# A change to a kernel

A Trainium2 kernel in raw Bass. Each change is traced through the code before it is run; then its result is given, and at the end why.

## The inputs

From the reference program:

~~~python
kernel_name = 'mk_flamingo_gated_d1_seqx_r4_180e52'
~~~

The reference program's inputs, by name, type and shape:

~~~text
x: float32 [8, 512, 256]
ctx_768: float32 [8, 512, 192]
g_xattn: float32 [1]
g_ffn: float32 [1]
L0_xattn_Wq: float32 [256, 256]
L0_xattn_Wk: float32 [256, 192]
L0_xattn_Wv: float32 [256, 192]
L0_xattn_Wo: float32 [256, 256]
L0_xattn_bo: float32 [256]
L0_ffn_router_ln_scale: float32 [256]
L0_ffn_router_ln_bias: float32 [256]
L0_ffn_router_w: float32 [8, 256]
L0_ffn_router_b: float32 [8]
L0_ffn_expert_ln_scale: float32 [8, 256]
L0_ffn_expert_ln_bias: float32 [8, 256]
L0_ffn_w1: float32 [8, 1024, 256]
L0_ffn_b1: float32 [8, 1024]
L0_ffn_w2: float32 [8, 256, 1024]
L0_ffn_b2: float32 [8, 256]
~~~

## The kernel

This version passes the check below. Parts that the changes do not touch are left out, as marked.

~~~python
from contextlib import ExitStack
import concourse.bass as bass
from concourse import mybir
ALU = mybir.AluOpType
ACT = mybir.ActivationFunctionType
AX = mybir.AxisListType
F32 = mybir.dt.float32
F16 = mybir.dt.float16
I32 = mybir.dt.int32
P = 128
W_SCALE = 64.0
LN_EPS, LN2_EPS = 1e-5, 1e-6
FAR_BELOW = -3.0e38
# ... lines 14 to 16 left out
def build(nc, x, ctxT, g_xattn, g_ffn, WqT, WkT, WvT, WoT, bo, rls, rlb, rwT, rb, els, elb, w1T, b1, w2T, b2, out):
    B, S, D = x.shape
    DKV = ctxT.shape[1]
    E, _, H = w1T.shape
    HEADS, HD = 4, D // 4
    T = B * S
    NT_TOK = S // P
    DC = D // P
    KVP = DKV // 2
    HC = H // P
    NT = (2 * T) // TILE + E - 1
    REGION = T + TILE
# ... lines 29 to 40 left out
    def bc(ap1, n):
        return ap1.rearrange("(a d) -> a d", a=1).to_broadcast([n, ap1.shape[0]])
    with ExitStack() as stack:
        def sb(name, shape, dt=F32):
            return stack.enter_context(nc.sbuf_tensor(name, shape, dt))
# ... lines 46 to 51 left out
        def take(n_bytes, dt=F32):
            at = used[0]
            used[0] += n_bytes
            assert used[0] <= E * HC * D * 4
            v = arena[:, at // 4:(at + n_bytes) // 4]
# ... lines 57 to 106 left out
        before = sb("before", [P, P], F16)
# ... lines 108 to 112 left out
        rbias = sb("rbias", [P, E])
# ... lines 114 to 120 left out
        code = sb("code", [P, NT_TOK, E])
        code_i = sb("code_i", [P, NT_TOK, E], I32)
        region_i, region_f = sb("region_i", [P, E], I32), sb("region_f", [P, E])
        base = sb("base", [P, E])
        tok_i, tok_f = sb("tok_i", [P, T // P], I32), sb("tok_f", [P, T // P])
        pad_i = sb("pad_i", [P, 2], I32)
        pad_rows = sb("pad_rows", [P, 2, ROW])
        logit, logit2 = sb("logit", [P, NT_TOK, E]), sb("logit2", [P, NT_TOK, E])
        hot1, hot2 = sb("hot1", [P, NT_TOK, E]), sb("hot2", [P, NT_TOK, E])
        hot16 = sb("hot16", [P, NT_TOK, E], F16)
        tmp8 = sb("tmp8", [P, NT_TOK, E])
        top = sb("top", [P, 8, NT_TOK])
        place = sb("place", [P, NT_TOK, E])
        slot_f, slot_i = sb("slot_f", [P, 2, NT_TOK]), sb("slot_i", [P, 2, NT_TOK], I32)
        tile_i, tile_f = sb("tile_i", [P, NT], I32), sb("tile_f", [P, NT])
        cnt_i, cnt_f = sb("cnt_i", [P, E], I32), sb("cnt_f", [P, E])
        cum, one8 = sb("cum", [P, E]), sb("one8", [P, E])
        past, past_n = sb("past", [P, NT, E]), sb("past_n", [P, NT, E])
        tab = sb("tab", [P, 4, NT])
        tile_expert, tile_row = sb("tile_expert", [P, NT], I32), sb("tile_row", [P, NT], I32)
        pad_at = sb("pad_at", [P, E], I32)
        psum = stack.enter_context(nc.psum_tensor("psum", [P, 8, 512], F32))
        bank_s = [psum[:, i, :] for i in (0, 1)]
        bank_t = [psum[:, i, :] for i in (2, 3)]
        bank_o = [psum[:, i, :] for i in (4, 5)]
        bank_m = [psum[:, i, :] for i in (6, 7)]
        bank_h = [psum[:, i, :] for i in (0, 1, 2, 3)]
        bank_y = [psum[:, i, :] for i in (4, 5)]
        bank_z = psum[:, 6, :]
        small_in = sem("small_in")
        wqkvo_in = [sem(f"wqkvo_in{i}") for i in range(2)]
        x_loaded, ctx_loaded, xres_loaded = sem("x_loaded"), sem("ctx_loaded"), sem("xres_loaded")
        stage_in = [sem(f"stage_in{i}") for i in range(2)]
        const_pool, const_dve = sem("const_pool"), sem("const_dve")
        gates_done, gates_tanh, rbias_mm, rbias_done = sem("gates_done"), sem("gates_tanh"), sem("rbias_mm"), sem("rbias_done")
        wqkvo_hi, wqkvo_lo = sem("wqkvo_hi"), sem("wqkvo_lo")
        ln_stats, ln_done, ln_step = sem("ln_stats"), sem("ln_done"), sem("ln_step")
        ctx_hi_done, ctx_lo_done = sem("ctx_hi_done"), sem("ctx_lo_done")
        res_ready = sem("res_ready")
        side_mm, side_hi, side_done = sem("side_mm"), sem("side_hi"), sem("side_done")
        turned_hi, turned_copied, turned_lo = sem("turned_hi"), sem("turned_copied"), sem("turned_lo")
        score_mm, max_done, exp_done = sem("score_mm"), sem("max_done"), sem("exp_done")
        pT_mm, pT_hi_done, pT_lo_done, pv_mm = sem("pT_mm"), sem("pT_hi_done"), sem("pT_lo_done"), sem("pv_mm")
        on_done, q_placed, k_placed = sem("on_done"), sem("q_placed"), sem("k_placed")
        x_scale_ready, z_scale_ready = sem("x_scale_ready"), sem("z_scale_ready")
        x2_stored = sem("x2_stored")
        z_stats = sem("z_stats")
        z_done, z_step = sem("z_done"), sem("z_step")
        dve, chain = sem("dve"), sem("chain")
        masked, gap_sub, inv_done, gate_step = sem("masked"), sem("gap_sub"), sem("inv_done"), sem("gate_step")
        x_bn, z_bn = sem("x_bn"), sem("z_bn")
        gap_done, gap_exp = sem("gap_done"), sem("gap_exp")
        rows_ready, rows_sent = sem("rows_ready"), sem("rows_sent")
        stage_scaled, stage_hi, stage_lo = sem("stage_scaled"), sem("stage_hi"), sem("stage_lo")
        w2_hi_done, w2_lo_done = sem("w2_hi_done"), sem("w2_lo_done")
        pads_ready, pads_sent, tables = sem("pads_ready"), sem("pads_sent"), sem("tables")
        rows_in = [sem(f"rows_in{i}") for i in range(2)]
        zT_mm, z_aff_done, z_hi_done, z_lo_done = sem("zT_mm"), sem("z_aff_done"), sem("z_hi_done"), sem("z_lo_done")
        h_mm, gelu_done, h_hi_done, h_lo_done = sem("h_mm"), sem("gelu_done"), sem("h_hi_done"), sem("h_lo_done")
        y_mm, y_done, y_added = sem("y_mm"), sem("y_done"), sem("y_added")
        out_stored = sem("out_stored")
# ... lines 182 to 189 stand in the diff
        class Step:
            def __init__(self, name, bank, n, k, hi, bank_before, needs):
                self.name, self.unit, self.bank, self.n, self.k, self.hi = name, UNIT_OF[name], bank, n, k, hi
                self.kind, self.half = name.rstrip("01"), int(name[-1]) if name[-1].isdigit() else 0
                self.bank_before, self.needs = bank_before, needs
        def numbered(names, n0, turned0, own0, hi0):
            steps, turned, own, hi, at = [], turned0, own0, hi0, {}
            for i, name in enumerate(names):
                is_turned = name.rstrip("01") in TURNED
                before = steps[i - 2] if i > 1 else None
                bank_before = (before.kind in TURNED, before.k + 1) if before else (False, own0 - 1 + i)
                at[name] = (is_turned, (turned if is_turned else own) + 1)
                steps.append(Step(name, i % 2, n0 + i, turned if is_turned else own, hi, bank_before, at.get(NEEDS.get(name))))
                turned += is_turned
                own += not is_turned
                hi += name.rstrip("01") in ("oT", "q", "k", "v")
            return steps
        FIRST = numbered(PRE, 0, 0, 0, 0)
        LAST = numbered(POST, 16 * B - 8, 4 * B - 2, 12 * B - 6, 8 * B - 2)
        def steps_of(b):
            if isinstance(b, int) and b == 0:
                return numbered(PRE, 8, 2, 6, 6)
            names = POST if isinstance(b, int) and b == B - 1 else BOTH
            return numbered(names, b * 16, b * 4, b * 12, b * 8 + 4)
        def wait(eng, s, n):
            if not isinstance(n, int) or n > 0:
                eng.wait_ge(s, n)
        def settle(eng):
            eng.sem_inc(settled, 1)
        def over_batches(eng, body):
            body(0, 0)
            with eng.Fori(0, (B - 2) // 2) as i:
                body(i * 2 + 1, 1)
                body(i * 2 + 2, 0)
            body(B - 1, (B - 1) % 2)
        def over_tiles(eng, body):
            body(0, 0)
            with eng.Fori(0, (NT - 3) // 2) as i:
                body(i * 2 + 1, 1)
                body(i * 2 + 2, 0)
        PIECES = E * DC
        PIECE_BYTES = E * HC * D * 4 // PIECES
        AFTER_PRE, AFTER_EVEN = BEFORE_QKV // PIECE_BYTES, EARLY // PIECE_BYTES
        assert B % 2 == 0 and PIECES == 2 * B
        W1_UNITS = {False: (5, 13), True: (0, 1)}
        W2_FIRST_UNIT = 5
        def w2_piece(n, low):
            at = (n // 2) * 2 * HC * D + low * HC * D + (n % 2) * H
            return arena16[:, at:at + H]
        SMALL_LOADS = 11
        Q_DMAS, K_DMAS = 16 * 4, 16 * 8
        block = stack.enter_context(nc.Block())
        @block.sync
        def _(sp):
            sp.dma_start(x_in, x_v[0]).then_inc(x_loaded, 16)
            sp.dma_start(ctx_in[0:KVP], ctx_v[0]).then_inc(ctx_loaded, 16)
            sp.dma_start(stage[0][:, 0:512].rearrange("p (c n) -> p c n", c=DC), WqT.rearrange("(c p) n -> p c n", p=P)).then_inc(wqkvo_in[0], 16)
# ... lines 247 to 252 left out
            sp.dma_start(rbias[:, :], bc(rb, P)).then_inc(small_in, 16)
# ... lines 254 to 264 left out
            def batch(b, par):
                if not (isinstance(b, int) and b == B - 1):
# ... lines 267 to 281 left out
                final = isinstance(b, int) and b == B - 1
# ... lines 283 to 296 left out
                if not final:
                    place(steps_of(b), "k", 1 - par)
                    place(steps_of(b), "q", 1 - par)
# ... lines 300 to 305 left out
            def place(steps, kind, par):
# ... lines 307 to 309 left out
                for dst, placed, rows in where:
                    for row, src in zip(rows, (two_hi[kind], two_lo[kind])):
                        for i in range(2):
                            sp.dma_start(dst[par][row:row + HD, i:HEADS:2, :], src[i * HD:(i + 1) * HD, :, :]).then_inc(placed, 16)
# ... lines 314 to 317 left out
            place(FIRST, "k", 0)
            place(FIRST, "q", 0)
# ... lines 320 to 322 left out
            store_x2(B - 1)
# ... lines 324 to 326 left out
            for e in range(E):
                at = sp.value_load(pad_at[0:1, e:e + 1], min_val=e * REGION, max_val=e * REGION + T)
                sp.dma_start(rows_dram[bass.ds(at, TILE), :].rearrange("(s p) n -> p s n", p=P), pad_rows[:, :, :]).then_inc(pads_sent, 16)
            sp.wait_ge(tables, 2)
            sp.wait_ge(pads_sent, 16 * (2 + E))
            sp.wait_ge(rows_sent, 16 * 2 * NT_TOK * B)
            def load_rows(j, par):
                at = sp.value_load(tile_row[0:1, j:j + 1] if isinstance(j, int) else tile_row[0:1, bass.ds(j, 1)], min_val=0, max_val=E * REGION)
                sp.dma_start(rows_r[par][:, :, :], rows_dram[bass.ds(at, TILE), :].rearrange("(s p) n -> p s n", p=P)).then_inc(rows_in[par], 16)
# ... lines 336 to 343 left out
            sp.wait_ge(x2_stored, 16 * B)
# ... lines 345 to 348 left out
        def _(pool):
# ... lines 350 to 354 left out
            pool.iota(code_i[:, :, :], pattern=[[0, NT_TOK], [-1, E]], base=E, channel_multiplier=0).then_inc(const_pool, 1)
            pool.iota(region_i[:, :], pattern=[[REGION, E]], base=0, channel_multiplier=0).then_inc(const_pool, 1)
            pool.iota(tok_i[:, :], pattern=[[P, T // P]], base=0, channel_multiplier=1).then_inc(const_pool, 1)
            pool.iota(tile_i[:, :], pattern=[[1, NT]], base=0, channel_multiplier=0).then_inc(const_pool, 1)
            pool.iota(pad_i[:, :], pattern=[[P, 2]], base=T, channel_multiplier=1).then_inc(const_pool, 1)
            pool.wait_ge(const_pool, 10)
            pool.affine_select(out=ident[:, :], in_=ident[:, :], compare_op=ALU.not_equal, fill=1.0, base=0,
                               pattern=[[-1, P]], channel_multiplier=1).then_inc(const_pool, 1)
            pool.affine_select(out=before[:, :], in_=before[:, :], compare_op=ALU.is_gt, fill=0.0, base=0,
# ... lines 364 to 369 left out
            def scale_of_x(b):
                pool.wait_ge(ln_stats, b + 1)
                settle(pool)
                pool.tensor_tensor(rs[:, 8, :], mv[:, 0, :, 0], minus[:, :], ALU.mult)
                link(ln_step, b * 2 + 1, pool.tensor_scalar(rs[:, 0, :], mv[:, 0, :, 1], LN_EPS, None, ALU.add))
                link(ln_step, b * 2 + 2, pool.tensor_tensor(rs[:, 1, :], rs[:, 0, :], half[:, :], ALU.pow))
                pool.tensor_tensor(rs[:, 9, :], rs[:, 8, :], rs[:, 1, :], ALU.mult).then_inc(x_scale_ready, 1)
# ... lines 377 to 379 left out
            def residual(b):
                pool.wait_ge(xres_loaded, 16 * (b + 1))
                pool.tensor_tensor(x2, x2, tanh_bo[:, :].unsqueeze(1).to_broadcast([P, NT_TOK, D]), ALU.add).then_inc(res_ready, 1)
            def scale_of_z(b):
# ... lines 384 to 387 left out
                pool.tensor_tensor(rs[:, 10, :], mv[:, 1, :, 0], minus[:, :], ALU.mult)
                link(z_step, c + 1, pool.tensor_scalar(rs[:, 2, :], var, LN_EPS, None, ALU.add))
                link(z_step, c + 2, pool.tensor_tensor(rs[:, 3, :], rs[:, 2, :], half[:, :], ALU.pow))
                link(z_step, c + 3, pool.tensor_tensor(rs[:, 4, :], rs[:, 3, :], rs[:, 3, :], ALU.mult))
                link(z_step, c + 4, pool.tensor_tensor(rs[:, 5, :], rs[:, 4, :], var, ALU.mult))
                link(z_step, c + 5, pool.tensor_scalar(rs[:, 5, :], rs[:, 5, :], LN2_EPS, None, ALU.add))
                link(z_step, c + 6, pool.tensor_tensor(rs[:, 6, :], rs[:, 5, :], half[:, :], ALU.pow))
                link(z_step, c + 7, pool.tensor_tensor(rs[:, 7, :], rs[:, 3, :], rs[:, 6, :], ALU.mult))
                pool.tensor_tensor(rs[:, 11, :], rs[:, 10, :], rs[:, 7, :], ALU.mult).then_inc(z_scale_ready, 1)
# ... lines 397 to 420 left out
            def batch(b, par):
                first, final = isinstance(b, int) and b == 0, isinstance(b, int) and b == B - 1
# ... lines 423 to 428 left out
                if not first:
# ... lines 430 to 435 left out
                if not first:
# ... lines 437 to 439 left out
                if not first:
                    scatter(b - 1)
            over_batches(pool, batch)
            scale_of_z(B - 1)
# ... lines 444 to 446 left out
            scatter(B - 1)
            pool.wait_ge(x2_stored, 16 * B)
            def add_rows(j, par):
# ... lines 450 to 453 left out
                for s in range(2):
                    pool.indirect_dma_start(acc_dram[:, :], bass.IndirectOffsetOnAxis(ap=y_idx[par][:, s:s + 1], axis=0),
                                            y_out[par][:, s, :], None, compute_op=ALU.add).then_inc(y_added, 16)
# ... lines 457 to 462 left out
        def _(act):
# ... lines 464 to 471 left out
            def side(step, b, par):
                if step.kind in ("out", "logits", "prefix"):
                    return
                act.wait_ge(side_mm, step.n + 1)
                c, src = step.half, bank_m[step.bank]
                if step.kind in TURNED:
                    act.activation({"xT": xT_hi, "zT": zrT_hi}[step.kind][:, c, :], src, ACT.Copy).then_inc(turned_hi, 1)
                    wait(act, turned_lo, step.k - 1)
                    act.activation(turned[step.half], src, ACT.Copy).then_inc(turned_copied, 1)
                elif step.kind == "oT":
                    act.activation(oT_hi[:, c, :], src, ACT.Copy).then_inc(side_hi, 1)
                elif step.kind == "v":
                    act.activation(v_hi[par][:, 2 * c:2 * c + 2, :].rearrange("p j d -> p (j d)"), src, ACT.Copy, scale=1.0 / W_SCALE).then_inc(side_hi, 1)
                else:
                    if not (isinstance(b, int) and b == 0):
                        act.wait_ge(*((q_placed, Q_DMAS * b) if step.kind == "q" else (k_placed, K_DMAS * b)))
                    act.activation(two_hi[step.kind][:, c, :], src, ACT.Copy, scale=(QSCALE if step.kind == "q" else 1.0) / W_SCALE).then_inc(side_hi, 1)
            def normalise_x(b):
                act.wait_ge(x_scale_ready, b + 1)
                for j in range(NT_TOK):
                    last = act.activation(xn[:, j, :], x_in[:, j, :], ACT.Identity, bias=rs[:, 9, j:j + 1], scale=rs[:, 1, j:j + 1])
                last.then_inc(ln_done, 1)
            def normalise_z(b):
                act.wait_ge(z_scale_ready, b + 1)
                for j in range(NT_TOK):
                    last = act.activation(rows_w[:, j, 0:D], x2[:, j, :], ACT.Identity, bias=rs[:, 11, j:j + 1], scale=rs[:, 7, j:j + 1])
                last.then_inc(z_done, 1)
            def w2_high(n):
                if n == 0:
                    act.wait_ge(ln_done, B)
                    act.wait_ge(ctx_lo_done, B)
                    act.wait_ge(side_mm, 16 * (B - 1))
                elif n == AFTER_PRE:
                    act.wait_ge(pv_mm, (B - 1) * UNITS)
                elif n == AFTER_EVEN:
                    act.wait_ge(pv_mm, B * UNITS)
                act.wait_ge(stage_in[n % 2], 16 * (PIECES // 2 + n // 2 + 1))
                act.activation(w2_piece(n, 0), stage[n % 2][:, :], ACT.Copy, scale=W_SCALE).then_inc(w2_hi_done, 1)
            def exponentials(b, u):
                g, t, j = b * UNITS + u, u % 2, u // HEADS
                act.wait_ge(max_done, g + 1)
                wait(act, pT_mm, g - 1)
                if u % HEADS == 0:
                    wait(act, on_done, b * NT_TOK + j - 1)
                act.activation(prob[t], bank_s[t], ACT.Exp, bias=neg_max[:, t:t + 1],
                               accum_out=p_sum[:, j % 2, u % HEADS:u % HEADS + 1]).then_inc(exp_done, 1)
            def batch(b, par):
                first, final = isinstance(b, int) and b == 0, isinstance(b, int) and b == B - 1
                for u in range(UNITS):
                    g, t = b * UNITS + u, u % 2
                    if u < UNITS - 1:
                        exponentials(b, u + 1)
                    elif not final:
                        exponentials(b + 1, 0)
                    act.wait_ge(pT_mm, g + 1)
                    wait(act, pv_mm, g - 1)
                    act.activation(pT_hi[t], bank_t[t], ACT.Copy).then_inc(pT_hi_done, 1)
                    for step in steps_of(b):
                        if int(step.unit) == u:
                            side(step, b - 1 if step.name in POST else b + 1, 1 - par)
                    if u == 0 and not final:
# ... lines 533 to 539 stand in the diff
                        n = b * 2 + s
                        act.wait_ge(stage_in[s], b * 16 + 16)
                        act.activation(stage[s][:, :], stage[s][:, :], ACT.Copy, scale=W_SCALE).then_inc(stage_scaled, 1)
                        act.wait_ge(stage_scaled, n + 1)
                        act.activation(w1_hi[:, n * H:(n + 1) * H] if isinstance(n, int) else w1_hi[:, bass.ds(n * H, H)],
                                       stage[s][:, :], ACT.Copy).then_inc(stage_hi, 1)
                    if final and 0 <= u - W2_FIRST_UNIT < AFTER_EVEN:
                        w2_high(u - W2_FIRST_UNIT)
                    if u == 14 and not first:
                        gap(b - 1)
            def gap(b):
                act.wait_ge(gap_done, b + 1)
                act.activation(top[:, 5, :], top[:, 4, :], ACT.Exp).then_inc(gap_exp, 1)
            ctx_high(0)
            normalise_x(0)
            for step in FIRST:
                side(step, 0, 0)
            exponentials(0, 0)
            over_batches(act, batch)
            for step in LAST:
                if step.name == "zT0":
                    normalise_z(B - 1)
                side(step, B - 1, (B - 1) % 2)
                if step.name in ("oT1", "zT1"):
                    for n in range(2):
                        w2_high(AFTER_EVEN + n + (0 if step.name == "oT1" else 2))
            gap(B - 1)
            for n in range(AFTER_EVEN + 4, PIECES):
                w2_high(n)
            act.wait_ge(tables, 2)
            def rows_high(j):
                act.wait_ge(z_aff_done, j + 1)
                act.activation(z_hi[:, :, :], z_aff[:, :, :], ACT.Copy).then_inc(z_hi_done, 1)
            def gelus(j):
                e = act.value_load(tile_expert[0:1, j:j + 1] if isinstance(j, int) else tile_expert[0:1, bass.ds(j, 1)], min_val=0, max_val=E - 1)
                for m in range(HC // 2):
                    act.wait_ge(h_mm, j * 4 + m + 1)
                    wait(act, h_lo_done, (j - 1) * 4 + m + 1)
                    for i in range(2):
                        hc = 2 * m + i
                        last = act.activation(hid[:, m, i * TILE:(i + 1) * TILE], bank_h[m][:, i * TILE:(i + 1) * TILE], ACT.Gelu,
                                              bias=b1_s[:, bass.ds(e * HC + hc, 1)], scale=1.0 / W_SCALE)
                    last.then_inc(gelu_done, 1)
            rows_high(0)
            gelus(0)
            rows_high(1)
            def tile(j):
                gelus(j + 1)
                rows_high(j + 2)
            with act.Fori(0, NT - 2) as i:
                tile(i)
            gelus(NT - 1)
        @block.tensor
        def _(pe):
            def products(dst, pairs, start=True, stop=True):
                for i, (a, b_) in enumerate(pairs):
                    last = pe.matmul(dst, a, b_, start=start and i == 0, stop=stop and i == len(pairs) - 1)
# ... lines 597 to 599 left out
            def side(step, b, par):
                dst, c, kind = bank_m[step.bank], step.half, step.kind
# ... lines 602 to 606 left out
                if kind in ("xT", "oT", "zT"):
                    if kind == "xT":
                        pe.wait_ge(ln_done, b + 1)
                        src = xn
                    elif kind == "oT":
                        pe.wait_ge(on_done, (b + 1) * NT_TOK)
                        src = o_n[par]
                    else:
                        pe.wait_ge(z_done, b + 1)
                        src = rows_w
                    for j in range(NT_TOK):
                        last = pe.transpose(dst[:, j * P:(j + 1) * P], src[:, j, c * P:(c + 1) * P], ident[:, :])
                elif kind in ("q", "k"):
                    if step.name == "k0":
# ... lines 621 to 644 left out
                elif kind == "logits":
# ... lines 646 to 695 left out
            def batch(b, par):
                first, final = isinstance(b, int) and b == 0, isinstance(b, int) and b == B - 1
                for u in range(UNITS):
# ... lines 699 to 704 left out
                    for step in steps_of(b):
                        if step.unit == u:
# ... lines 707 to 709 left out
                    elif not first:
                        weigh(g - 1, UNITS - 1, 1 - par, b - 1)
                    for step in steps_of(b):
                        if step.unit == u + 0.5:
                            side(step, b - 1 if step.name in POST else b + 1, 1 - par)
            over_batches(pe, batch)
            weigh(B * UNITS - 1, UNITS - 1, (B - 1) % 2, B - 1)
            for st in LAST:
                side(st, B - 1, (B - 1) % 2)
# ... lines 719 to 727 left out
            def hidden(j, e):
                pe.wait_ge(z_lo_done, j + 1)
                for m in range(HC // 2):
                    wait(pe, gelu_done, (j - 1) * 4 + m + 1)
                    for i in range(2):
                        pairs = []
                        for c in range(DC):
                            at = e * (DC * H) + c * H + (2 * m + i) * P
                            pairs += three(w1_hi[:, bass.ds(at, P)], w1_lo[:, bass.ds(at, P)], z_hi[:, c, :], z_lo[:, c, :])
# ... lines 737 to 751 left out
            pe.wait_ge(side_done, 12 * B)
# ... lines 753 to 762 left out
            hidden(NT - 1, expert_of(NT - 1))
            back(NT - 2, expert_of(NT - 2), (NT - 2) % 2)
            back(NT - 1, expert_of(NT - 1), (NT - 1) % 2)
        @block.vector
        def _(v):
            v.memset(ones[:, :], 1.0).then_inc(dve, 1)
            v.memset(one8[:, :], 1.0).then_inc(dve, 1)
            v.wait_ge(const_pool, 10)
            v.tensor_copy(code[:, :, :], code_i[:, :, :]).then_inc(dve, 1)
            v.tensor_copy(region_f[:, :], region_i[:, :]).then_inc(dve, 1)
            v.tensor_copy(base[:, :], region_i[:, :]).then_inc(dve, 1)
            v.tensor_copy(tok_f[:, :], tok_i[:, :]).then_inc(dve, 1)
            v.tensor_copy(tile_f[:, :], tile_i[:, :]).then_inc(dve, 1)
            v.tensor_copy(pad_rows[:, :, D + COL_TOKEN], pad_i[:, :]).then_inc(pads_ready, 1)
            v.wait_ge(small_in, 16 * SMALL_LOADS)
            for k in range(DC):
                v.tensor_copy(rlb_bc[:, k, :], rlb_s[:, k:k + 1].to_broadcast([P, P])).then_inc(dve, 1)
                v.tensor_scalar(rw_sc[:, k, :], rw_raw[:, k, :], rls_s[:, k:k + 1], W_SCALE, ALU.mult, ALU.mult).then_inc(dve, 1)
            v.wait_ge(dve, 11)
            v.tensor_copy(rw_hi[:, :, :], rw_sc[:, :, :]).then_inc(dve, 1)
            v.wait_ge(dve, 12)
            v.tensor_tensor(rw_lo[:, :, :], rw_sc[:, :, :], rw_hi[:, :, :], ALU.subtract).then_inc(const_dve, 1)
            v.wait_ge(gates_tanh, 2)
            v.tensor_scalar(gxw[:, :], gx[:, :], 1.0 / W_SCALE, None, ALU.mult).then_inc(dve, 1)
            v.tensor_scalar(tanh_bo[:, :], tanh_bo[:, :], gx[:, 0:1], None, ALU.mult).then_inc(gates_done, 1)
            def x_stats(b, j):
                if j == 0:
                    v.wait_ge(x_loaded, 16 * (b + 1))
                    wait(v, ln_done, b)
                v.bn_stats(stats[:, 0, j, :], x_in[:, j, :]).then_inc(x_bn, 1)
                if j == NT_TOK - 1:
                    v.wait_ge(x_bn, (b + 1) * NT_TOK)
                    settle(v)
                    for i in range(NT_TOK):
                        last = v.bn_aggr(mv[:, 0, i, :], stats[:, 0, i, :])
                    last.then_inc(ln_stats, 1)
            def z_statistics(b, n):
                v.wait_ge(side_done, n)
                for j in range(NT_TOK):
                    last = v.bn_stats(stats[:, 1, j, :], x2[:, j, :])
                last.then_inc(z_bn, 1)
                v.wait_ge(z_bn, b + 1)
                settle(v)
                for j in range(NT_TOK):
                    last = v.bn_aggr(mv[:, 1, j, :], stats[:, 1, j, :])
                last.then_inc(z_stats, 1)
            v.wait_ge(dve, 13)
            for j in range(NT_TOK):
                x_stats(0, j)
            for i, (hi, lo, src) in enumerate([
                    (wq_hi, wq_lo, stage[0][:, 0:512]), (wo_hi, wo_lo, stage[0][:, 512:1024]),
                    (wk_hi, wk_lo, stage[1][0:KVP, 0:512]), (wv_hi, wv_lo, stage[1][0:KVP, 512:1024])]):
                v.wait_ge(wqkvo_in[i // 2], 32)
                v.tensor_scalar(hi[:, :, :].rearrange("p c n -> p (c n)"), src, W_SCALE, None, ALU.mult).then_inc(wqkvo_hi, 1)
                v.wait_ge(wqkvo_hi, i + 1)
                v.scalar_tensor_tensor(out=lo[:, :, :].rearrange("p c n -> p (c n)"), in0=src, scalar=W_SCALE,
                                       in1=hi[:, :, :].rearrange("p c n -> p (c n)"), op0=ALU.mult, op1=ALU.subtract).then_inc(wqkvo_lo, 1)
# ... lines 820 to 853 stand in the diff
                chained(c + 2, v.reciprocal(top[:, 6, :], top[:, 6, :]))
                chained(c + 3, v.tensor_scalar(top[:, 6, :], top[:, 6, :], gf[:, 0:1], None, ALU.mult))
                chained(c + 4, v.tensor_tensor(rows_w[:, :, D + COL_G2], top[:, 6, :], top[:, 5, :], ALU.mult))
# ... lines 857 to 879 stand in the diff
                    half_of = x2[:, 2 * c:2 * c + 2, :].rearrange("p j d -> p (j d)")
                    v.scalar_tensor_tensor(out=half_of, in0=src, scalar=gxw[:, 0:1], in1=half_of, op0=ALU.mult, op1=ALU.add).then_inc(side_done, 1)
                    return
                v.wait_ge(side_hi, step.hi + 1)
                if kind == "oT":
                    v.tensor_tensor(oT_lo[:, c, :], src, oT_hi[:, c, :], ALU.subtract).then_inc(side_done, 1)
                elif kind == "v":
                    h, l = (t[par][:, 2 * c:2 * c + 2, :].rearrange("p j d -> p (j d)") for t in (v_hi, v_lo))
                    v.scalar_tensor_tensor(out=l, in0=src, scalar=1.0 / W_SCALE, in1=h, op0=ALU.mult, op1=ALU.subtract).then_inc(side_done, 1)
                else:
                    v.scalar_tensor_tensor(out=two_lo[kind][:, c, :], in0=src, scalar=(QSCALE if kind == "q" else 1.0) / W_SCALE, in1=two_hi[kind][:, c, :],
                                           op0=ALU.mult, op1=ALU.subtract).then_inc(side_done, 1)
            for st in FIRST:
                side(st, 0, 0)
            def batch(b, par):
                first, final = isinstance(b, int) and b == 0, isinstance(b, int) and b == B - 1
                for u in range(UNITS):
# ... lines 897 to 902 stand in the diff
                        normalise(b, u // HEADS - 1, par)
                    elif u == 0 and not first:
                        normalise(b - 1, NT_TOK - 1, 1 - par)
                    if final and 0 <= u - W2_FIRST_UNIT < AFTER_EVEN:
# ... lines 907 to 917 stand in the diff
                                       op0=ALU.mult, op1=ALU.subtract).then_inc(w2_lo_done, 1)
            def row_max(g, t):
                v.wait_ge(score_mm, g + 1)
                wait(v, exp_done, g - 1)
                v.tensor_reduce(neg_max[:, t:t + 1], bank_s[t], AX.X, ALU.max, negate=True).then_inc(max_done, 1)
            def normalise(b, j, par):
                n = b * NT_TOK + j
                v.wait_ge(pv_mm, (n + 1) * HEADS)
                wait(v, on_done, n)
                v.reciprocal(p_inv[:, :], p_sum[:, j % 2, :]).then_inc(inv_done, 1)
                v.wait_ge(inv_done, n + 1)
                v.tensor_tensor(o_n[par][:, j, :].rearrange("p (h d) -> p h d", h=HEADS),
                                bank_o[j % 2][:, 0:D].rearrange("p (h d) -> p h d", h=HEADS),
                                p_inv[:, :].unsqueeze(2).to_broadcast([P, HEADS, HD]), ALU.mult).then_inc(on_done, 1)
            row_max(0, 0)
            row_max(1, 1)
            over_batches(v, batch)
            normalise(B - 1, NT_TOK - 1, (B - 1) % 2)
            for step in LAST:
                side(step, B - 1, (B - 1) % 2)
                if step.name == "out1":
                    z_statistics(B - 1, step.k + 1)
# ... lines 940 to 947 stand in the diff
            v.tensor_copy(pad_at[:, :], base[:, :]).then_inc(tables, 1)
            chained(next(links), v.tensor_tensor(cnt_f[:, :], base[:, :], region_f[:, :], ALU.subtract))
            chained(next(links), v.tensor_scalar(cnt_i[:, :], cnt_f[:, :], float(TILE - 1), None, ALU.add))
            chained(next(links), v.tensor_scalar(cnt_i[:, :], cnt_i[:, :], TILE.bit_length() - 1, None, ALU.arith_shift_right))
            chained(next(links), v.tensor_copy(cnt_f[:, :], cnt_i[:, :]))
            chained(next(links), v.tensor_tensor_scan(cum[:, :], one8[:, :], cnt_f[:, :], 0.0, ALU.mult, ALU.add))
            shape = [P, NT, E]
            chained(next(links), v.tensor_tensor(past[:, :, :], tile_f[:, :].unsqueeze(2).to_broadcast(shape),
                                                 cum[:, :].unsqueeze(1).to_broadcast(shape), ALU.is_ge))
            chained(next(links), v.tensor_tensor(past_n[:, :, :], past[:, :, :], cnt_f[:, :].unsqueeze(1).to_broadcast(shape), ALU.mult))
            chained(next(links), v.tensor_reduce(tab[:, 0, :], past[:, :, :], AX.X, ALU.add))
            chained(next(links), v.tensor_reduce(tab[:, 1, :], past_n[:, :, :], AX.X, ALU.add))
            chained(next(links), v.tensor_tensor(tab[:, 1, :], tile_f[:, :], tab[:, 1, :], ALU.subtract))
            chained(next(links), v.tensor_scalar(tab[:, 2, :], tab[:, 0, :], float(E), float(TILE), ALU.is_lt, ALU.mult))
            chained(next(links), v.tensor_tensor(tab[:, 1, :], tab[:, 1, :], tab[:, 2, :], ALU.mult))
            chained(next(links), v.tensor_scalar(tile_expert[:, :], tab[:, 0, :], float(E - 1), None, ALU.min))
            v.scalar_tensor_tensor(out=tile_row[:, :], in0=tab[:, 0, :], scalar=float(REGION), in1=tab[:, 1, :],
                                   op0=ALU.mult, op1=ALU.add).then_inc(tables, 1)
            v.wait_ge(tables, 2)
            for n in range(AFTER_EVEN + 4, PIECES):
                w2_low(n)
            def expert_of(j):
                return v.value_load(tile_expert[0:1, j:j + 1] if isinstance(j, int) else tile_expert[0:1, bass.ds(j, 1)], min_val=0, max_val=E - 1)
            def rows_split(j, par, e):
                v.wait_ge(zT_mm, j + 1)
                wait(v, z_hi_done, j)
                for c in range(DC):
                    col = bass.ds(e * DC + c, 1)
                    last = v.tensor_scalar(z_aff[:, c, :], bank_z[:, c * TILE:(c + 1) * TILE], els_s[:, col], elb_s[:, col], ALU.mult, ALU.add)
                last.then_inc(z_aff_done, 1)
                v.tensor_copy(extras[:, j if isinstance(j, int) else bass.ds(j, 1), :, :] if isinstance(j, int) else
                              extras[:, bass.ds(j, 1), :, :].rearrange("p a s n -> p (a s) n"), rows_r[par][:, :, D:ROW])
                v.wait_ge(z_hi_done, j + 1)
                v.tensor_tensor(z_lo[:, :, :], z_aff[:, :, :], z_hi[:, :, :], ALU.subtract).then_inc(z_lo_done, 1)
            def split_hidden(j, par):
                wait(v, y_mm, j - 1)
                for m in range(HC // 2):
                    cols = slice(m * 2 * TILE, (m + 1) * 2 * TILE)
                    v.wait_ge(gelu_done, j * 4 + m + 1)
                    v.tensor_copy(h_hi[par][:, cols], hid[:, m, :]).then_inc(h_hi_done, 1)
                    v.wait_ge(h_hi_done, j * 4 + m + 1)
                    v.tensor_tensor(h_lo[par][:, cols], hid[:, m, :], h_hi[par][:, cols], ALU.subtract).then_inc(h_lo_done, 1)
            def finish_rows(j, par, e):
                mine = extras[:, j, :, :] if isinstance(j, int) else extras[:, bass.ds(j, 1), :, :].rearrange("p a s n -> p (a s) n")
                wait(v, y_added, 32 * (j - 1))
                wait(v, y_done, j)
                v.tensor_copy(y_idx[par][:, :], mine[:, :, COL_TOKEN])
                v.scalar_tensor_tensor(out=gate[:, :], in0=mine[:, :, COL_E1], scalar=code[:, 0, bass.ds(e, 1)], in1=mine[:, :, COL_DG],
                                       op0=ALU.is_equal, op1=ALU.mult).then_inc(gate_step, 1)
                v.wait_ge(gate_step, j * 3 + 1)
                v.tensor_tensor(gate[:, :], gate[:, :], mine[:, :, COL_G2], ALU.add).then_inc(gate_step, 1)
                v.wait_ge(y_mm, j + 1)
                v.scalar_tensor_tensor(out=y_out[par][:, :, :], in0=bank_y[par][:, :].rearrange("p (s d) -> p s d", s=2), scalar=1.0 / W_SCALE,
                                       in1=b2_all[:, bass.ds(e, 1), :].to_broadcast([P, 2, D]), op0=ALU.mult, op1=ALU.add).then_inc(gate_step, 1)
                v.wait_ge(gate_step, j * 3 + 3)
                for s in range(2):
                    last = v.tensor_scalar(y_out[par][:, s, :], y_out[par][:, s, :], gate[:, s:s + 1], None, ALU.mult)
# ... lines 1005 to 1017 left out
def kernel(**inputs):
# ... lines 1019 to 1023 left out
    E = a("L0_ffn_w1").shape[0]
# ... lines 1025 to 1047 left out
    for name, value in arrays.items():
        value = np.ascontiguousarray(value)
        maps[f"in_{name}"] = value
        args.append(nc.dram_tensor(f"in_{name}", value.shape, mybir.dt.from_np(value.dtype), kind="ExternalInput").ap())
# ... lines 1052 to 1055 left out
~~~

## The check

Each version is built for the chip and then run in the instruction-level simulator with its race detector on. The run must end, and the outputs must be finite and agree with the reference within bounds. A version can fail by a data race, a semaphore race, a deadlock, NaN or inf, wrong values, a read of memory that it has not written, or a refusal by the build. The simulator fills memory that was never written with NaN and refuses most reads of bytes that still belong to an earlier tile.

## Change 1, to the kernel above

~~~diff
--- before.py
+++ after.py
@@ -182,8 +182,8 @@
         settled = sem("settled")
         PRE = ["xT0", "xT1", "k0", "k1", "q0", "q1", "v0", "v1"]
         POST = ["oT0", "oT1", "out0", "out1", "zT0", "zT1", "logits", "prefix"]
-        UNIT_OF = {"oT0": 1, "oT1": 2, "out0": 3, "out1": 4, "xT0": 7, "xT1": 7.5, "k0": 8, "k1": 9, "q0": 10,
-                   "q1": 11, "zT0": 11.5, "zT1": 12, "v0": 12.5, "logits": 13, "v1": 14, "prefix": 15}
+        UNIT_OF = {"oT0": 1, "oT1": 2, "out0": 3, "out1": 4, "xT0": 7, "xT1": 7.5, "k0": 8, "k1": 9, "zT0": 9.5, "q0": 10,
+                   "zT1": 10.5, "q1": 11, "logits": 12, "v0": 12.5, "v1": 13, "prefix": 14.5}
         BOTH = list(UNIT_OF)
         NEEDS = {"q0": "xT1", "logits": "zT1", "out0": "oT1"}
         TURNED = ("xT", "zT")
@@ -533,7 +533,7 @@
                         ctx_high(b + 1)
                     if u == 6 and not final:
                         normalise_x(b + 1)
-                    if u == 9 and not first:
+                    if u == 8 and not first:
                         normalise_z(b - 1)
                     if u in W1_UNITS[final]:
                         s = W1_UNITS[final].index(u)
@@ -820,34 +820,35 @@
             v.wait_ge(rbias_mm, 1)
             v.tensor_tensor(rbias[:, :], bank_s[0][:, 0:E], rbias[:, :], ALU.add).then_inc(rbias_done, 1)
             CHAIN = 19
+            OF_TOKENS = [P, NT_TOK, E]
             def chained(c, ins):
                 ins.then_inc(chain, 1)
                 v.wait_ge(chain, c)
-            def route(b, step):
-                c = b * CHAIN
+            def argmax(c, k):
+                src, hot = ((logit, hot1), (logit2, hot2))[k]
+                chained(c + 1, v.tensor_reduce(top[:, 2 * k, :], src[:, :, :], AX.X, ALU.max))
+                chained(c + 2, v.tensor_tensor(tmp8[:, :, :], src[:, :, :], top[:, 2 * k, :].unsqueeze(2).to_broadcast(OF_TOKENS), ALU.is_equal))
+                chained(c + 3, v.tensor_tensor(tmp8[:, :, :], tmp8[:, :, :], code[:, :, :], ALU.mult))
+                chained(c + 4, v.tensor_reduce(top[:, 2 * k + 1, :], tmp8[:, :, :], AX.X, ALU.max))
+                chained(c + 5, v.tensor_tensor(hot[:, :, :], code[:, :, :], top[:, 2 * k + 1, :].unsqueeze(2).to_broadcast(OF_TOKENS), ALU.is_equal))
+            def logits_and_first(b, step):
                 v.wait_ge(side_mm, step.n + 1)
-                shape = [P, NT_TOK, E]
                 v.scalar_tensor_tensor(out=logit[:, :, :], in0=bank_m[step.bank][:, 0:NT_TOK * E].rearrange("p (j e) -> p j e", j=NT_TOK),
-                                       scalar=1.0 / W_SCALE, in1=rbias[:, :].unsqueeze(1).to_broadcast(shape),
+                                       scalar=1.0 / W_SCALE, in1=rbias[:, :].unsqueeze(1).to_broadcast(OF_TOKENS),
                                        op0=ALU.mult, op1=ALU.add).then_inc(side_done, 1)
                 v.wait_ge(side_done, step.k + 1)
-                for k, (src, hot) in enumerate([(logit, hot1), (logit2, hot2)]):
-                    at = c + k * 5
-                    chained(at + 1, v.tensor_reduce(top[:, 2 * k, :], src[:, :, :], AX.X, ALU.max))
-                    chained(at + 2, v.tensor_tensor(tmp8[:, :, :], src[:, :, :], top[:, 2 * k, :].unsqueeze(2).to_broadcast(shape), ALU.is_equal))
-                    chained(at + 3, v.tensor_tensor(tmp8[:, :, :], tmp8[:, :, :], code[:, :, :], ALU.mult))
-                    chained(at + 4, v.tensor_reduce(top[:, 2 * k + 1, :], tmp8[:, :, :], AX.X, ALU.max))
-                    chained(at + 5, v.tensor_tensor(hot[:, :, :], code[:, :, :], top[:, 2 * k + 1, :].unsqueeze(2).to_broadcast(shape), ALU.is_equal))
-                    if k == 0:
-                        v.scalar_tensor_tensor(out=logit2[:, :, :], in0=hot1[:, :, :], scalar=FAR_BELOW, in1=logit[:, :, :],
-                                               op0=ALU.mult, op1=ALU.add).then_inc(masked, 1)
-                        v.wait_ge(masked, b + 1)
+                argmax(b * CHAIN, 0)
+            def second(b):
+                v.scalar_tensor_tensor(out=logit2[:, :, :], in0=hot1[:, :, :], scalar=FAR_BELOW, in1=logit[:, :, :],
+                                       op0=ALU.mult, op1=ALU.add).then_inc(masked, 1)
+                v.wait_ge(masked, b + 1)
+                argmax(b * CHAIN + 5, 1)
+            def both(b):
                 v.tensor_tensor(top[:, 4, :], top[:, 2, :], top[:, 0, :], ALU.subtract).then_inc(gap_sub, 1)
                 v.wait_ge(gap_sub, b + 1)
                 v.tensor_tensor(hot16[:, :, :], hot1[:, :, :], hot2[:, :, :], ALU.add).then_inc(gap_done, 1)
-            def slots(b, step):
+            def gates(b):
                 c = b * CHAIN + 10
-                shape = [P, NT_TOK, E]
                 v.wait_ge(z_done, b + 1)
                 v.wait_ge(gap_exp, b + 1)
                 chained(c + 1, v.tensor_scalar(top[:, 6, :], top[:, 5, :], 1.0, None, ALU.add))
@@ -857,23 +858,27 @@
                 v.tensor_tensor(rows_w[:, :, D + COL_DG], top[:, 6, :], rows_w[:, :, D + COL_G2], ALU.subtract)
                 v.tensor_copy(rows_w[:, :, D + COL_E1], top[:, 1, :])
                 v.tensor_copy(rows_w[:, :, D + COL_TOKEN], tok_f[:, b * NT_TOK:(b + 1) * NT_TOK] if isinstance(b, int) else tok_f[:, bass.ds(b * NT_TOK, NT_TOK)])
+            def places(b, step):
+                c = b * CHAIN + 14
                 v.wait_ge(side_mm, step.n + 1)
-                chained(c + 5, v.tensor_tensor(place[:, :, :], bank_m[step.bank][:, 0:NT_TOK * E].rearrange("p (j e) -> p j e", j=NT_TOK),
-                                               base[:, :].unsqueeze(1).to_broadcast(shape), ALU.add))
+                chained(c + 1, v.tensor_tensor(place[:, :, :], bank_m[step.bank][:, 0:NT_TOK * E].rearrange("p (j e) -> p j e", j=NT_TOK),
+                                               base[:, :].unsqueeze(1).to_broadcast(OF_TOKENS), ALU.add))
                 v.tensor_tensor(base[:, :], bank_m[step.bank][:, NT_TOK * E:(NT_TOK + 1) * E], base[:, :], ALU.add).then_inc(side_done, 1)
-                chained(c + 6, v.tensor_tensor(tmp8[:, :, :], hot1[:, :, :], place[:, :, :], ALU.mult))
-                chained(c + 7, v.tensor_reduce(slot_f[:, 0, :], tmp8[:, :, :], AX.X, ALU.add))
-                chained(c + 8, v.tensor_tensor(tmp8[:, :, :], hot2[:, :, :], place[:, :, :], ALU.mult))
-                chained(c + 9, v.tensor_reduce(slot_f[:, 1, :], tmp8[:, :, :], AX.X, ALU.add))
+                chained(c + 2, v.tensor_tensor(tmp8[:, :, :], hot1[:, :, :], place[:, :, :], ALU.mult))
+                chained(c + 3, v.tensor_reduce(slot_f[:, 0, :], tmp8[:, :, :], AX.X, ALU.add))
+            def slots(b):
+                c = b * CHAIN + 17
+                chained(c + 1, v.tensor_tensor(tmp8[:, :, :], hot2[:, :, :], place[:, :, :], ALU.mult))
+                chained(c + 2, v.tensor_reduce(slot_f[:, 1, :], tmp8[:, :, :], AX.X, ALU.add))
                 v.tensor_copy(slot_i[:, :, :], slot_f[:, :, :]).then_inc(rows_ready, 1)
             def side(step, b, par):
                 src, c, kind = bank_m[step.bank], step.half, step.kind
                 if kind in TURNED:
                     return
                 if kind == "logits":
-                    return route(b, step)
+                    return logits_and_first(b, step)
                 if kind == "prefix":
-                    return slots(b, step)
+                    return places(b, step)
                 if kind == "out":
                     v.wait_ge(side_mm, step.n + 1)
                     v.wait_ge(res_ready, b + 1)
@@ -897,6 +902,10 @@
                     g, t = b * UNITS + u, u % 2
                     if not (final and u >= UNITS - 2):
                         row_max(g + 2, t)
+                    if u == 13 and not first:
+                        second(b - 1)
+                    if u == 15 and not first:
+                        gates(b - 1)
                     v.wait_ge(pT_hi_done, g + 1)
                     v.tensor_tensor(pT_lo[t], bank_t[t], pT_hi[t], ALU.subtract).then_inc(pT_lo_done, 1)
                     if u % HEADS == 0 and u > 0:
@@ -907,11 +916,15 @@
                         w2_low(u - W2_FIRST_UNIT)
                     if u < NT_TOK and not final:
                         x_stats(b + 1, u)
+                    if u == 13 and not first:
+                        both(b - 1)
                     if u == 5 and not first:
                         z_statistics(b - 1, [step.k for step in steps_of(b) if step.name == "out1"][0] + 1)
                     for step in steps_of(b):
-                        if int(step.unit) == u:
+                        if int(step.unit + (step.name == "prefix")) == u:
                             side(step, b - 1 if step.name in POST else b + 1, 1 - par)
+                    if u == 15 and not first:
+                        slots(b - 1)
             def w2_low(n):
                 v.wait_ge(w2_hi_done, n + 1)
                 v.scalar_tensor_tensor(out=w2_piece(n, 1), in0=stage[n % 2][:, :], scalar=W_SCALE, in1=w2_piece(n, 0),
@@ -940,8 +953,12 @@
                     w2_low(AFTER_EVEN)
                     w2_low(AFTER_EVEN + 1)
                 if step.name == "logits":
+                    second(B - 1)
+                    both(B - 1)
                     w2_low(AFTER_EVEN + 2)
                     w2_low(AFTER_EVEN + 3)
+                    gates(B - 1)
+            slots(B - 1)
             t0 = B * CHAIN
             links = iter(range(t0 + 1, t0 + 100))
             v.wait_ge(side_done, 12 * B)
~~~

### Trace

1. Hunks in order.
   - UNIT_OF: zT0 moves 11.5 to 9.5, zT1 12 to 10.5, logits 13 to 12, v1 14 to 13, prefix 15 to 14.5. BOTH, built from it, is reordered. This touches step numbers, bank_m parity and the side_mm, side_done and turned thresholds.
   - ACT: `normalise_z(b - 1)` moves from u 9 to u 8 (rows_w, z_done).
   - DVE: route and slots are split into argmax, logits_and_first, second, both, gates, places and slots (top, tmp8, hot1, hot2, hot16, place, base, slot_f, slot_i; chain, masked, gap_sub, gap_done).
   - DVE `side`: dispatches logits_and_first and places.
   - DVE `batch`: second and both go at u 13, gates and slots at u 15, and the prefix side is shifted to u 15.
   - DVE tail over LAST: the same calls in order.

2. Numbering. The new BOTH is oT0, oT1, out0, out1, xT0, xT1, k0, k1, zT0, q0, zT1, q1, logits, v0, v1, prefix. It still has 16 names: 4 turned, 12 own, 8 hi. Within hi, the order oT, k, q, v is unchanged.
   - Own offsets become k0 4, k1 5, q0 6, q1 7, logits 8, v0 9, v1 10, prefix 11. Only logits and v0 exchange places.
   - For b=1 own runs 12 to 23; for b=2 it starts at 24, which equals `b * 12`.
   - Thresholds come from `step.k`. A fixed number for v1 (offset 10) or q1 (offset 7) in an unprinted wait would still hold.

3. Do engines visit steps in that numbering?
   - PE issues integers at the start part of u and halves at its end: k1 9, zT0 9.5, q0 10, zT1 10.5, q1 11, logits 12, v0 12.5, v1 13, prefix 14.5. This is ascending.
   - ACT uses `int(step.unit)`: zT0 at 9, q0 then zT1 at 10, in list order.
   - DVE: logits then v0 at 12, v1 at 13, and `int(14.5 + 1)` = 15 for prefix.
   The side_done increments therefore arrive in numbered order.

4. Could a bank_m half be overwritten before it is drained? bank_before names steps[i-2].
   - zT0 (i=8) follows k0; q0 follows k1; zT1 follows zT0; q1 follows q0; logits (12) follows zT1; v0 follows q1; v1 follows logits; prefix (15) follows v0.
   - Turned and own predecessors are distinguished by `before.kind in TURNED`.
   - At a batch boundary, own0-1+i needs the last two names to be own steps. They are v1 and prefix (BOTH), v0 and v1 (PRE), or logits and prefix (POST).
   - For b=2, own0=24: i=0 waits for 23, which is v1 (k=22) done.
   PE's wait itself is in left-out lines, but its operands are right.

5. Could z be read too early, or the earlier normalise_z hang?
   - z_statistics(b-1) runs on DVE at u 5, after out1 at u 4. Pool's scale_of_z gives z_scale_ready. ACT at u 8 does `act.wait_ge(z_scale_ready, b + 1)` and increments z_done. PE's zT0 at 9.5 does `pe.wait_ge(z_done, b + 1)`.
   - ACT at u 9 then waits side_mm for zT0, which PE issues at the end of u 9. xT1 at 7.5 has the same shape.
   - Pool's batch order is mostly left out. xT0 and xT1, which it must also process, are copied by ACT at u 7, still before u 8, and the turned order xT0, xT1, zT0, zT1 is kept.
   - rows_w reuse after scatter hangs on scale_of_z, whose opening lines are not printed; the move leaves ACT behind the same semaphore.

6. Turned buffers. zT0 has turned k = 4b+2 and ACT waits `turned_lo >= k - 1`, so xT0's use of turned[0] is over. zT1 likewise waits past xT1. zT writes zrT_hi and q reads xT_hi, so interleaving zT1 between q0 and q1 clobbers nothing. For zrT_hi reuse, ACT passes side_mm of a step that PE issues after the previous logits before it writes again.

7. Chain arithmetic with CHAIN 19. For batch 0: argmax 0 waits 1..5; second calls `argmax(b * CHAIN + 5, 1)`, 6..10; gates c=10, 11..14; places c=14, 15..17; slots c=17, 18..19. The next batch starts at 20. Program order is u 12, u 13, u 15 start, u 15 side, u 15 end, so every wait is met by the increment just before it. The tail's `t0 = B * CHAIN` still matches.

8. Data in the split router.
   - second reads hot1 (chain 5 waited) and logit (side_done waited), then waits masked.
   - both reads top 2 and top 0 and hot2 after chain 10, and gap_sub is waited before hot16 increments gap_done.
   - hot16's previous PE read ended before the previous places passed side_mm.
   - places reads hot1; slots reads hot2 and place; tmp8 reuse is chained each time. The next logits at u 12 cannot overwrite hot1 before slots at u 15 on the same queue.
   - base is read by the place op, which is waited, before base is written.
   - slot_i follows chain 19.
   - The three unchained rows_w writes in gates precede several waited DVE instructions before rows_ready. The Trainium skill's PSUM page describes the VectorE queue as strict FIFO, and the printed order before rows_ready is kept.

9. Is there a cycle around the gate?
   - DVE at u 13 needs score 15 and pT 13, plus v1 only after both. both increments gap_done.
   - PE's prefix at 14.5 comes after that. ACT's gap(b-1) at the end of u 14 uses the same gap_done, and needs max_done 16, given by DVE's row_max at the start of u 13.
   - DVE at u 15 does row_max first, then waits gap_exp in gates. ACT reaches gap without anything from DVE u 15.
   - places waits for a prefix that PE issued at the end of u 14, which depends on DVE no later than u 14.
   No cycle appears in the printed lines.

10. First, final and tail.
   - b=0 skips second, gates, both and slots, and PRE has no logits.
   - Final B-1 runs them for B-2.
   - The LAST loop does logits, second, both, two w2_low, gates, then the prefix side and `slots(B-1)`. ACT runs w2_high AFTER_EVEN+2 and +3, then gap(B-1). DVE's matching w2_low calls come before gates waits gap_exp, and both, which increments gap_done for gap, comes before them.

11. Legality and names: OF_TOKENS replaces the old shape, and `shape` is defined again in the tail before use. The SBUF operands are those of the old ops, still on DVE.

12. The riskiest new access is PE's read of hot16 for prefix half a unit after DVE writes it, together with the earlier zT. The first rests on gap_done from u 13 and the second on z_done. The remaining doubt lies in the unprinted Pool order and PE waits. The forecast is that the reordered version runs to the end with correct values.

Verdict before the run: it passes the check (chance of passing: 83 in 100).

### Result

The version passed the check.

## Why change 1 passed

A near version deadlocked:

~~~text
DeadlockException: Deadlock detected!
simulate(): machine quiescent with 19 timeline(s) still parked — deadlock:
  core 0 I-1390: parked on SemWait { wait: SyncWait { sync_type: semaphore, id: 122, ant_name: Some("side_mm"), wait_mode: sem_ge_reg, wait_value: None, wait_reg: Some("Activation_tmp_1342") }, receive_overhead_ns: 8 }
  core 0 I-170: parked on SemWait { wait: SyncWait { sync_type: semaphore, id: 142, ant_name: Some("z_done"), wait_mode: sem_ge_reg, wait_value: None, wait_reg: Some("SP_tmp_140") }, receive_overhead_ns: 0 }
[cut]
~~~

From that version to this one:

~~~diff
--- before.py
+++ after.py
@@ -534,5 +534,5 @@
                     if u == 6 and not final:
                         normalise_x(b + 1)
-                    if u == 9 and not first:
+                    if u == 8 and not first:
                         normalise_z(b - 1)
                     if u in W1_UNITS[final]:
~~~

The rule comes from the code: ACT is one in-order stream, and for each `u` its loop runs `if int(step.unit) == u: side(...)` before `normalise_z`. The change moves zT0 from 11.5 to 9.5, so ACT copies it at u 9.

That copy does `act.wait_ge(side_mm, step.n + 1)`. PE's zT0 first does `pe.wait_ge(z_done, b + 1)`, and z_done comes from ACT's `last.then_inc(z_done, 1)`. `normalise_z(b - 1)` therefore has to run before ACT's sides of u 9. `if u == 8 and not first:` puts it there, after `z_statistics` at u 5 on DVE.

The near version differs in that one line, `u == 9`. ACT then waits on side_mm for zT0, with the z_done increment standing behind that wait on its own queue, while PE waits on z_done.

The message fits. I-1390 is parked on side_mm with an `Activation_tmp` register, and I-170 on z_done with an `SP_tmp` register, so SP is starved of z_done too. PE's entry is cut, so naming zT0 as the step is likely rather than stated. Both waits take register values, which fits the `Fori` batches. In the kernel before the change, u 9 was safe because zT0 stood at 11.5.

The trace in hindsight. The forecast was right. Step 5 decided it: z_done at u 8, the zT0 wait at u 9. It did not spell out that ACT runs a unit's sides before `normalise_z`, which is why u 9 would hang.

One number is false. Step 12 says prefix reads hot16 "half a unit after DVE writes it"; `both` runs at u 13 and prefix at 14.5, one and a half units later.

Steps 4, 5, 6 and 9 lean on left-out PE and Pool lines, as do the hot16 and slot_i reads in step 8. The simulator pass settles the doubt about Pool's order and PE's waits for the simulator; a run on the chip is not run.

To carry over. When a consumer step is moved earlier in a software-pipelined schedule, check on each in-order engine that the increment the step depends on is issued before that same engine's wait for the step's result, including the order of calls within one unit.
